# A change to a kernel

A Trainium2 kernel in raw Bass. Each change is traced through the code before it is run; then its result is given, and at the end why.

## The inputs

From the reference program:

~~~python
kernel_name = 'mk_decoder_postln_d1_seqx_r4_331bc4'
~~~

The reference program's inputs, by name, type and shape:

~~~text
x: float32 [16, 112, 1024]
ctx_4096: float32 [16, 375, 1024]
L0_attn_Wqkv: float32 [1024, 768]
L0_attn_bqkv: float32 [768]
L0_attn_Wo: float32 [256, 1024]
L0_attn_bo: float32 [1024]
L0_xattn_Wq: float32 [1024, 1024]
L0_xattn_bq: float32 [1024]
L0_xattn_Wk: float32 [1024, 1024]
L0_xattn_bk: float32 [1024]
L0_ffn_gate_qweight: int32 [128, 2752]
L0_ffn_gate_scales: float32 [8, 2752]
L0_ffn_gate_qzeros: int32 [8, 344]
L0_ffn_gate_g_idx: int32 [1024]
L0_ffn_up_qweight: int32 [128, 2752]
L0_ffn_up_scales: float32 [8, 2752]
L0_ffn_up_qzeros: int32 [8, 344]
L0_ffn_up_g_idx: int32 [1024]
L0_ffn_down_qweight: int32 [344, 1024]
L0_ffn_down_scales: float32 [21, 1024]
L0_ffn_down_qzeros: int32 [21, 128]
L0_ffn_down_g_idx: int32 [2752]
~~~

## The kernel

This version passes the check below. Parts that the changes do not touch are left out, as marked.

~~~python
from contextlib import ExitStack
import numpy as np
import concourse.bass as bass
from concourse import mybir
F32 = mybir.dt.float32
F16 = mybir.dt.float16
BF16 = mybir.dt.bfloat16
I32 = mybir.dt.int32
U32 = mybir.dt.uint32
ALU = mybir.AluOpType
ACT = mybir.ActivationFunctionType
AX = mybir.AxisListType
RMAX = bass.bass_isa.ReduceOp.max
P = 128
EPS = 1e-5
PASSES = ((0, 0), (0, 1), (1, 0))
def decoder_layer(nc, t_in, out):
    x_d, ctx_d = t_in["x"], t_in["ctx_4096"]
    NB, S, D = x_d.shape
# ... lines 20 to 24 left out
    KC = D // P
    HC = HD // P
    GB = 4
    NG = NB // GB
    TG = GB * S
    NT = NB * S
    NI = -(-FF // P)
    FP = NI * P
    LASTC = FF - (NI - 1) * P
    TT = NT // P
    HALF = 512
    CP = [min(P, CTX - c * P) for c in range(-(-CTX // P))]
# ... lines 37 to 39 left out
    NP = 4
    NF = NT // 2
    OPS = 7
# ... lines 43 to 49 left out
    h_d = nc.dram_tensor("h_scratch", (TT, P, NI, 2, P), F16).ap()
# ... lines 51 to 54 left out
    with ExitStack() as ctx:
# ... lines 56 to 59 left out
        ARENA = 203 * 1024
        arena = sb("arena", [P, ARENA // 4], F32)
        def carve(byte, shape, dt):
            size = {F32: 4, I32: 4, U32: 4, F16: 2, BF16: 2}[dt]
            n = int(np.prod(shape)) * size
            assert byte % 4 == 0 and n % 4 == 0 and byte + n <= ARENA, (byte, n)
            v = arena[:, byte // 4:(byte + n) // 4]
            if dt is not F32:
                v = v.bitcast(dt)
            if len(shape) == 2:
                v = v.rearrange("p (a b) -> p a b", b=shape[1])
            elif len(shape) == 3:
                v = v.rearrange("p (a b c) -> p a b c", b=shape[1], c=shape[2])
            elif len(shape) == 4:
                v = v.rearrange("p (a b c d) -> p a b c d", b=shape[1], c=shape[2], d=shape[3])
            return v
        at_x2t = 0
        at_tab = at_x2t + KC * NT * 4
        at_rest = at_tab + 4 * 2 * D + 2 * FP + 2 * 2 * D
# ... lines 79 to 88 left out
        x2t = carve(at_x2t, [2, KC, NT], F16)
        wk = carve(at_x2t, [KC, D], F32)
        wq = [carve(at_x2t + KC * D * 4 + i * KC * P * 4, [KC, P], F32) for i in range(2)]
# ... lines 92 to 133 left out
        flat = [t_in[f"L0_ffn_{m}_scales"].shape[0] * t_in[f"L0_ffn_{m}_scales"].shape[1] // P
# ... lines 135 to 151 left out
        sel_w = carve(at_xb + 2 * sum(NX) + 2, [FP], BF16)
        assert at_xb + 2 * sum(NX) + 2 + 2 * FP <= at_tab
        SUMS = KC * NT * 4
# ... lines 155 to 161 stand in the diff
        qw = [[carve(at_f + (s * 2 + m) * 4 * P, [P], U32) for m in range(2)] for s in range(2)]
        at_f += 16 * P
        wbuf_d = carve(at_f, [D], F32)
# ... lines 165 to 171 stand in the diff
        h_f = carve(at_f, [TG], F32)
        g_a = [carve(at_f + (1 + i) * TG * 4, [TG], F32) for i in range(2)]
        g_b, g_c, g_d = [carve(at_f + (3 + i) * TG * 4, [TG], F32) for i in range(3)]
        g_act = g_a[0]
        up_c = wf32[:, D:D + TG]
# ... lines 177 to 193 stand in the diff
        yf = [carve(at_x2t + (2 + i) * D * 4, [D], F32) for i in range(2)]
        ident = sb("ident", [P, P], F32)
        ones = sb("ones", [P, 1], F32)
# ... lines 197 to 205 left out
        bqc, bkc, v2, v2s, c0 = col("bqc", KC), col("bkc", KC), col("v2", KC), col("v2s", KC), col("c0")
# ... lines 207 to 223 left out
        psum = ctx.enter_context(nc.psum_tensor("psum", [P, 8 * 512], F32))
        bk = [psum[:, i * 512:(i + 1) * 512] for i in range(8)]
# ... lines 226 to 242 left out
        s_x1o = [sem(f"x1_parts_out{i}") for i in range(2)]; s_x1t = [sem(f"x1T_pair{q}_in") for q in range(NB // 2)]
# ... lines 244 to 260 left out
        s_wk = sem("wk_in"); s_wq = [sem(f"wq_in{i}") for i in range(2)]
# ... lines 262 to 277 left out
        s_z = sem("no_low_part"); s_wh = sem("weights_hi_ready"); s_wl = sem("weights_lo_ready")
# ... lines 279 to 285 left out
        s_pr, PR0 = s_qk, 2 * HC * NG
# ... lines 287 to 293 left out
        s_tt, TT0 = s_xs[0:2], 16 * NG
# ... lines 295 to 301 left out
        NGATHER = 3 * NI - 1
        def down_no(i):
            if isinstance(i, int) and i >= NI - 2:
                return NGATHER - NI + i
            return 3 * i + 4
        def is_last(i):
            return isinstance(i, int) and i == NI - 1
        def chunk_in(n, c):
            return (32 if c == CC - 1 else 16) * (n + 1)
        def known(n, limit):
            return isinstance(n, int) and n < limit
# ... lines 313 to 326 left out
        def _(dve):
# ... lines 328 to 335 left out
            def norm_stats(y, k, summed, first):
                n = y.shape[0]
                for h in range(2):
                    dve.wait_ge(summed, first + h)
                    dve.bn_stats(st[0:n, 6 * h:6 * h + 6], y[:, h * HALF:(h + 1) * HALF]).then_inc(s_st, 1)
# ... lines 341 to 345 left out
            def x1_lo(n, b):
                dve.wait_ge(s_x1h, n + 1)
                dve.scalar_tensor_tensor(x1p[0:S, b % 2, 1, :], yo[0:S, b % 2, :], XS, x1p[0:S, b % 2, 0, :],
                                         ALU.mult, ALU.subtract).then_inc(s_x1l, 1)
            def norm_apply(y, k, done):
                n = y.shape[0]
                dve.wait_ge(s_rstd, k + 1)
                dve.tensor_scalar(y, y, mv[0:n, 0:1], rstd[0:n, :], ALU.subtract, ALU.mult).then_inc(done, 1)
            def x_lo(g, places):
                for k in places:
                    c = KC - 1 - k
                    dve.wait_ge(s_xh, KC * g + k + 1)
                    dve.scalar_tensor_tensor(xtp[:, 1, c, :], bk[xt_bank[k % 4]][:, 0:TG], fx, xtp[:, 0, c, :],
                                             ALU.mult, ALU.subtract).then_inc(s_xl, 1)
# ... lines 360 to 388 left out
            def self_attention(g, more, beside=()):
# ... lines 390 to 419 left out
                for c in range(HC):
                    dve.wait_ge(s_oh, HC * g + c + 1)
                    dve.scalar_tensor_tensor(otp[:, 1, c, :], bk[3 - c][:, 0:TG], fo, otp[:, 0, c, :], ALU.mult,
                                             ALU.subtract).then_inc(s_ol, 1)
# ... lines 424 to 429 left out
                for b in range(GB):
# ... lines 431 to 435 left out
                    for h in range(2):
                        cols = slice(h * HALF, (h + 1) * HALF)
                        dve.wait_ge(s_w, 2 * n + h + 1)
                        dve.scalar_tensor_tensor(yo[0:S, b % 2, cols], bk[4 + 2 * (b % 2) + h][0:S, :], ko[0:S, :],
                                                 xr[0:S, b % 2, cols], ALU.mult, ALU.add).then_inc(s_y, 1)
# ... lines 441 to 567 left out
            for k in range(KC):
                c = KC - 1 - k
                dve.wait_ge(s_wph, k + 1)
                dve.scalar_tensor_tensor(wqp[:, c, 1, :], wqkv[:, c, :], fww[:, 0:1], wqp[:, c, 0, :], ALU.mult,
                                         ALU.subtract).then_inc(s_wpl, 1)
# ... lines 573 to 606 left out
            def context_largest(n):
                dve.wait_ge(s_cr, n + 1)
                dve.tensor_reduce(pwc, rows_of_max[0 if known(n, 2) else 1], AX.X, ALU.max).then_inc(s_cf, 1)
# ... lines 610 to 622 left out
            def context_lo(n, b, c):
                dve.wait_ge(s_ch, CC * n + c + 1)
                dve.scalar_tensor_tensor(cxp[b % 2][0:CP[c], c, 1, :], cx[0:CP[c], c, :], fc[0:CP[c], b:b + 1],
                                         cxp[b % 2][0:CP[c], c, 0, :], ALU.mult, ALU.subtract).then_inc(s_cl, 1)
# ... lines 627 to 632 left out
            def add_attended(n, b):
# ... lines 634 to 640 left out
                dve.wait_ge(s_yout[b % 2], 16 * NB // 2 + slot_fills(n, b))
                if not known(n, 2):
                    dve.wait_ge(s_lo, n - 1)
                for h in range(2):
                    cols = slice(h * HALF, (h + 1) * HALF)
                    dve.wait_ge(s_at, 2 * n + h + 1)
                    dve.scalar_tensor_tensor(y[:, cols], bk[6 + h][0:S, :], rc3[0:S, b:b + 1],
                                             xr3[0:S, b % 2, cols], ALU.mult, ALU.add).then_inc(s_y3, 1)
# ... lines 649 to 680 left out
            def largest_of_m(lo, hi, to):
                dve.wait_ge(s_me, 2 + hi)
# ... lines 683 to 716 left out
            for c in reversed(range(KC)):
                dve.wait_ge(s_mh, KC - c)
                dve.scalar_tensor_tensor(mp[:, c, 1, :], m32[:, c, :], fm, mp[:, c, 0, :], ALU.mult,
                                         ALU.subtract).then_inc(s_ml, 1)
# ... lines 721 to 731 left out
            def masked(q, kind, s, e):
                if kind < 2:
                    w = wf32[:, kind * D:(kind + 1) * D]
                    dve.wait_ge(s_qw[s], 32 * (e + 1))
                    if not isinstance(q, int) or q >= 2:
                        dve.wait_ge(s_wh, q - 1)
                        dve.wait_ge(s_wl, q - 1)
# ... lines 739 to 742 left out
                else:
                    w = wbuf_d
                    dve.wait_ge(s_qd, 16 * (NI + 1) if is_last(e) else 16 * (e + 1))
                    dve.tensor_scalar(w.bitcast(U32), w.bitcast(U32), nib.bitcast(U32), 15,
                                      ALU.logical_shift_right, ALU.bitwise_and).then_inc(s_dq, 1)
            def scaled(q, kind, done=None):
# ... lines 749 to 756 left out
                dve.tensor_tensor(w, w.bitcast(U32), zeros, ALU.subtract).then_inc(s_dq, 1)
                dve.wait_ge(s_dq, 2 * q + 2)
                dve.tensor_tensor(w, w, scales, ALU.mult).then_inc(s_wf if done is None else done, 1)
            def dequant(q, kind, s, e):
                masked(q, kind, s, e)
                scaled(q, kind)
            def weight_sums(q, j):
# ... lines 764 to 771 left out
                dve.tensor_tensor(s2, s1, g1, ALU.subtract).then_inc(s_cmb, 1)
                dve.wait_ge(s_cmb, count + 3)
                dve.tensor_tensor(s4, g2, s2, ALU.subtract).then_inc(s_wf, 1)
            def hidden_f32(i, p, up, gate):
                n = LASTC if is_last(i) else P
# ... lines 777 to 781 left out
            def hidden_lo(i, p):
                n = LASTC if is_last(i) else P
                t, u, first = half_of(p, i)
                if first:
                    dve.wait_ge(s_ho[u], 32 * (i + 1))
                dve.wait_ge(s_hh, 4 * i + p + 2)
                cols = slice(t * TG, (t + 1) * TG)
                dve.tensor_tensor(h_st[0:n, 1, cols], h_f[0:n, :], h_st[0:n, 0, cols], ALU.subtract).then_inc(s_hl, 1)
            def hidden(i, t):
                if is_last(i):
# ... lines 792 to 794 left out
                hidden_f32(i, t, up_c if is_last(i) else bk[2 + t % 2][:, 0:TG], g_act)
                hidden_lo(i, t)
            def sum_lo(p, i):
                dve.wait_ge(s_th, TH0 + 2 * p + 2 - i)
                dve.scalar_tensor_tensor(xabp[i][0:S, 1, :].rearrange("p (c q) -> p c q", c=KC),
                                         xab[i][0:S, :].rearrange("p (q c) -> p c q", c=KC), XF,
                                         xabp[i][0:S, 0, :].rearrange("p (c q) -> p c q", c=KC),
# ... lines 802 to 827 stand in the diff
                dve.wait_ge(s_ad, AD0 + 7 * v + k)
            def six(v, b, bank):
# ... lines 830 to 849 left out
            def mixed_chunk(i, s, e):
                q = 3 * i + 2
                last = known(i, NI)
                v = 2 * (i - NP)
# ... lines 854 to 873 left out
                dequant(down_no(i), 2, s, i)
# ... lines 875 to 883 left out
            dequant(0, 0, 0, 0)
            dequant(1, 1, 0, 0)
# ... lines 886 to 891 stand in the diff
            mixed_chunk(NI - 2, 0, NI // 2 - 1)
            chunk(NI - 1, 1, NI // 2 - 1, False)
            with dve.Fori(0, TT // 2) as e:
                for s in range(2):
# ... lines 896 to 898 left out
                    for c in range(2):
                        cols = slice(c * HALF, (c + 1) * HALF)
                        dve.wait_ge(s_d, 2 * tile + c + 1)
                        dve.scalar_tensor_tensor(yf[s][:, cols], bk[2 * s + c], inv_d, xf[s][:, cols],
# ... lines 903 to 906 left out
        def _(pool):
# ... lines 908 to 947 left out
            pool.wait_ge(s_wk, 48)
            pool.memset(acc_v, 0.0).then_inc(s_pv, 1)
            pool.tensor_tensor(pc, bqc, bkc, ALU.mult).then_inc(s_pv, 1)
# ... lines 951 to 954 left out
            def m_chunk(e, i):
                m = 2 * e + i
                pool.wait_ge(s_wq[i], 16 * (e + 1))
                pool.tensor_tensor(part.rearrange("p (c x) -> p c x", c=KC), wq[i],
                                   bkc.unsqueeze(2).to_broadcast([P, KC, P]), ALU.mult).then_inc(s_uc, 1)
                for k, w in enumerate((D // 2, D // 4, D // 8)):
                    pool.wait_ge(s_uc, 4 * m + k + 1)
                    to = part[:, 0:w] if w > P else acc_u[:, bass.ds(m * P, P)]
                    pool.tensor_tensor(to, part[:, 0:w], part[:, w:2 * w], ALU.add).then_inc(s_uc, 1)
                pool.wait_ge(s_uc, 4 * m + 4)
                pool.tensor_tensor(part, wk[:, bass.ds(m, 1), :].rearrange("p o d -> p (o d)"),
                                   bqc[:, bass.ds(m, 1)].to_broadcast([P, D]), ALU.mult).then_inc(s_pu, 1)
# ... lines 967 to 973 left out
            def g_lo(k, y, q):
                t = slice(q * 2 * S, (q + 1) * 2 * S)
                pool.wait_ge(s_ge, k + 1)
                pool.tensor_tensor(gtp[:, 1, y, t], g_f, gtp[:, 0, y, t], ALU.subtract).then_inc(s_gl, 1)
            def x2_lo(n):
                pool.wait_ge(s_hi, n + 1)
                pool.tensor_tensor(x2p[0:S, 1, :], x2f[0:S, :], x2p[0:S, 0, :], ALU.subtract).then_inc(s_lo, 1)
            def cross_attention(g, more):
                for b, n, has in batches(g, more):
                    if not known(n, 1):
                        inverse_std(NB + n - 1, S)
# ... lines 985 to 987 left out
                    if not known(n, 1):
# ... lines 989 to 999 left out
            def low_part_of_last(q):
                pool.wait_ge(s_wl, q)
                pool.memset(wds[1][LASTC:P, 1, :], 0.0).then_inc(s_z, 1)
                pool.wait_ge(s_z, 1)
                pool.wait_ge(s_wh, q + 1)
# ... lines 1005 to 1012 stand in the diff
                    ins = pool.tensor_tensor(wds[s][:, 1, :], wbuf_d, wds[s][:, 0, :], ALU.subtract)
                elif sums:
                    low_of_operands(s, 4, OPS)
# ... lines 1016 to 1018 left out
                ins.then_inc(s_wl, 1)
            for m in range(2):
                low_part(m, 0, m)
            inverse_std(2 * NB - 1, S)
            x2_lo(NB - 1)
            def row_sums(p):
                (one1, one2), (two1, two2) = [
                    [x[0:S, :].rearrange("p (q c) -> p q c", c=KC)[:, :, h * KC // 2:(h + 1) * KC // 2] for h in range(2)]
                    for x in xab]
                pool.wait_ge(s_tx, TX0 + 32 * (p + 1))
                pool.tensor_tensor(two2, two2, two1, ALU.subtract).then_inc(s_tb, 1)
                pool.tensor_tensor(two1, two1, one1, ALU.subtract).then_inc(s_tb, 1)
                pool.wait_ge(s_tb, TB0 + 4 * p + 2)
                pool.tensor_tensor(one1, two2, one1, ALU.add).then_inc(s_tb, 1)
                pool.wait_ge(s_tb, TB0 + 4 * p + 3)
# ... lines 1034 to 1041 stand in the diff
                    low_part_of_last(down_no(i))
                else:
                    low_part(down_no(i), s, 2)
            def mixed_chunk(i, s):
                low_part(3 * i + 2, 1 - s, 0)
                if not known(i, NI):
                    low_part(3 * i + 3, 1 - s, 1, True)
                low_part(down_no(i), s, 2)
            for i in range(NP):
                chunk(i, i % 2, True)
            with pool.Fori(NP // 2, NI // 2 - 1) as e:
# ... lines 1053 to 1059 left out
        def _(act):
            act.sem_inc(s_me, 2)
            def x_hi(g, places):
                for k in places:
                    act.wait_ge(s_xt, KC * g + k + 1)
                    act.activation(xtp[:, 0, KC - 1 - k, :], bk[xt_bank[k % 4]][:, 0:TG], ACT.Identity, scale=fx).then_inc(s_xh, 1)
            def x1_hi(n, b, filled):
                act.wait_ge(s_n, n + 1)
                act.wait_ge(s_x1o[b % 2], 16 * filled)
                act.activation(x1p[0:S, b % 2, 0, :], yo[0:S, b % 2, :], ACT.Identity, scale=XS).then_inc(s_x1h, 1)
            def self_attention(g, more):
# ... lines 1071 to 1077 left out
                if known(g, 1):
                    act.wait_ge(s_wf1, T["fwo"])
                    for c in range(HC):
                        act.activation(wop[:, c, 0, :], wo[:, c, :], ACT.Identity, scale=fww[:, 1:2]).then_inc(s_woh, 1)
# ... lines 1082 to 1088 left out
                for c in range(HC):
                    act.wait_ge(s_o, HC * g + c + 1)
                    act.activation(otp[:, 0, c, :], bk[3 - c][:, 0:TG], ACT.Identity, scale=fo).then_inc(s_oh, 1)
# ... lines 1092 to 1098 left out
            for k in range(KC):
# ... lines 1100 to 1102 left out
                act.activation(wqp[:, c, 0, :], wqkv[:, c, :], ACT.Identity, scale=fww[:, 0:1]).then_inc(s_wph, 1)
# ... lines 1104 to 1108 left out
            wq_v = t_in["L0_xattn_Wq"].rearrange("(p c) x -> p c x", c=KC)
            def m_chunk(e, i, more):
                act.wait_ge(s_m, 2 * e + i + 1)
                if more:
                    act.wait_ge(s_uc, 4 * (2 * e + i) + 1)
                    act.dma_start(wq[i], wq_v[:, :, bass.ds((2 * e + 2 + i) * P, P)]).then_inc(s_wq[i], 16)
                act.activation(m32[:, bass.ds(2 * e + i, 1), :].rearrange("p a b -> p (a b)"),
                               psum[:, i * 1024:(i + 1) * 1024], ACT.Identity).then_inc(s_me, 1)
# ... lines 1117 to 1129 left out
            def x2_hi(n, b):
                act.wait_ge(s_n, NB + n + 1)
# ... lines 1132 to 1139 left out
                act.activation(x2p[0:S, 0, :], x2f[0:S, :], ACT.Identity).then_inc(s_hi, 1)
# ... lines 1141 to 1174 left out
            act.activation(v2, bk[6][:, 0:KC], ACT.Identity)
            act.activation(c0[0:S, :], bk[6][0:S, KC:KC + 1], ACT.Identity).then_inc(s_v2e, 1)
            act.wait_ge(s_fs, T["fm"])
            act.wait_ge(s_me, KC + 2)
            for c in reversed(range(KC)):
                if c < KC - 2:
                    act.wait_ge(s_ml, KC - 2 - c)
                act.activation(mp[:, c, 0, :], m32[:, c, :], ACT.Identity, scale=fm).then_inc(s_mh, 1)
# ... lines 1183 to 1191 left out
            g_out(KC, 0, 1)
            cross_attention(0, True)
            with act.Fori(1, NG - 1) as g:
# ... lines 1195 to 1202 stand in the diff
                    if stored is not None:
                        act.wait_ge(s_wds[s], WS0 + 16 * stored)
                    act.activation(wds[s][:, 0, :], wbuf_d, ACT.Identity).then_inc(s_wh, 1)
                else:
                    high_of_operands(s, 2 * kind, 2 * kind + 2).then_inc(s_wh, 1)
            def silu(p, gate, n=P):
                act.activation(gate[0:n, :], gate[0:n, :], ACT.Silu, scale=inv_g[0:n, :]).then_inc(s_si, 1)
            def hidden_hi(i, p):
                n = LASTC if is_last(i) else P
                t, u, first = half_of(p, i)
                if first:
                    act.wait_ge(s_ho[u], 32 * (i + 1))
                act.wait_ge(s_hf, 4 * i + p + 3)
                act.activation(h_st[0:n, 0, t * TG:(t + 1) * TG], h_f[0:n, :], ACT.Identity).then_inc(s_hh, 1)
            def hidden(i, t):
                joint = is_last(i)
                n = LASTC if joint else P
                act.wait_ge(s_gp, 4 * (i if i < NP else NP) + t + 1)
                act.wait_ge(s_hf, 4 * i + t + 2)
                act.activation(g_act[0:n, :], bk[t % 2][0:n, 0:TG], ACT.Silu, scale=inv_g[0:n, :]).then_inc(s_si, 1)
                if joint:
                    act.activation(up_c[0:n, :], bk[t % 2][P - n:P, 0:TG], ACT.Identity).then_inc(s_uo, 1)
                hidden_hi(i, t)
            def sum_hi(p, i):
                act.wait_ge(s_tb, TB0 + 4 * p + 4 - 2 * i)
                if p:
                    act.wait_ge(s_tt[i], TT0 + 16 * p)
                act.activation(xabp[i][0:S, 0, :].rearrange("p (c q) -> p c q", c=KC),
                               xab[i][0:S, :].rearrange("p (q c) -> p c q", c=KC), ACT.Identity,
                               scale=XF).then_inc(s_th, 1)
            def high_sums(q, s):
                act.wait_ge(s_wf, q + 1)
                high_of_operands(s, 4, OPS)
                high_of_operands(s, 2, 4).then_inc(s_wh, 1)
            def chunk(i, s, more):
                q = 3 * i + 2
# ... lines 1239 to 1261 stand in the diff
                act.activation(g_a[b], bank[0], ACT.Identity).then_inc(s_cp, 1)
            def mixed_chunk(i, s, e):
                q = 3 * i + 2
                last = known(i, NI)
                v = 2 * (i - NP)
                first_copied(i, v, 0, mixed_banks(s, 0))
                high_part(q, 1 - s, 0)
# ... lines 1269 to 1278 left out
                high_part(down_no(i), s, 2, e)
# ... lines 1280 to 1285 left out
            for m in range(2):
                high_part(m, 0, m)
# ... lines 1288 to 1296 left out
        def _(pe):
            def transposed_rows(g, places):
                for k in places:
# ... lines 1300 to 1304 left out
                    for b in range(GB):
                        mm = pe.transpose(bk[xt_bank[k % 4]][:, b * S:(b + 1) * S], xs[0:S, b, KC - 1 - k::KC],
                                          ident[0:S, 0:S])
                    mm.then_inc(s_xt, 1)
            def product(out, pairs, last=None):
                for k, (a, r) in enumerate(pairs):
                    mm = pe.matmul(out, a, r, start=(k == 0), stop=(k == len(pairs) - 1))
                return mm
            pe.wait_ge(s_const, 4)
            def self_attention(g, more):
                pe.wait_ge(s_xl, KC * (g + 1))
                if known(g, 1):
                    for c in reversed(range(KC)):
                        pe.wait_ge(s_wpl, KC - c)
                        for f in range(2):
                            for w, a in PASSES:
                                mm = pe.matmul(bk[2 + f][:, 0:TG], wqp[:, c, w, f * P:(f + 1) * P], xtp[:, a, c, :],
                                               start=(c == KC - 1 and (w, a) == PASSES[0]),
                                               stop=(c == 0 and (w, a) == PASSES[-1]))
                            if c == 0:
                                mm.then_inc(s_qk, 1)
# ... lines 1326 to 1338 left out
                for b in range(GB):
                    t = slice(b * S, (b + 1) * S)
                    mm = product(bk[2][0:S, t], [(qkt[:, c, t], qkt[:, HC + c, t]) for c in range(HC)])
                mm.then_inc(s_s, 1)
                for b in range(1, GB):
                    mm = v_rows(b)
                    if b % 2:
                        mm.then_inc(s_v, 1)
                pe.wait_ge(s_p, g + 1)
                pe.wait_ge(s_ve, 2 * g + 1)
                for b in range(GB):
                    mm = pe.transpose(bk[4][0:S, b * S:(b + 1) * S], pr[0:S, b, :], ident[0:S, 0:S])
                mm.then_inc(s_pt, 1)
# ... lines 1352 to 1355 left out
                for c in range(HC):
                    for b in range(GB):
                        mm = product(bk[3 - c][:, b * S:(b + 1) * S],
                                     [(v_sb[0:S, b, c * P:(c + 1) * P], pt[0:S, b, :])])
                    mm.then_inc(s_o, 1)
# ... lines 1361 to 1386 left out
            pe.wait_ge(s_wk, 48)
            def m_chunk(e, i):
                pe.wait_ge(s_wq[i], 16 * (e + 1))
                pe.wait_ge(s_me, 2 * e + i + 1)
                for h in range(2):
                    mm = product(bk[2 * i + h], [(wq[i][:, c, :], wk[:, c, h * HALF:(h + 1) * HALF])
                                                 for c in range(KC)])
                mm.then_inc(s_m, 1)
# ... lines 1395 to 1412 left out
            for h in range(2):
                mm = pe.matmul(psum[0:S, 2048 + h * HALF:2048 + (h + 1) * HALF], ones[:].to_broadcast([P, S]),
                               acc_u[:, h * HALF:(h + 1) * HALF], start=True, stop=True)
            mm.then_inc(s_ub, 1)
# ... lines 1417 to 1429 left out
            def probs_t(n):
# ... lines 1431 to 1433 left out
                for r in range(CC):
                    mm = pe.transpose(bk[4][0:CP[r], r * P:r * P + S], sp_[0:S, r * P:r * P + CP[r]],
                                      ident[0:S, 0:S])
                mm.then_inc(s_pt3, 1)
# ... lines 1438 to 1463 left out
            for c in reversed(range(KC)):
                pe.wait_ge(s_ml, KC - c)
                for y in range(2):
                    for w, a in PASSES:
                        mm = pe.matmul(bk[2 + y][:, 0:2 * S], mp[:, c, w, y * P:(y + 1) * P], x1t[:, a, c, 0:2 * S],
                                       start=(c == KC - 1 and (w, a) == PASSES[0]),
                                       stop=(c == 0 and (w, a) == PASSES[-1]))
                    if c == 0:
                        mm.then_inc(s_g, 1)
# ... lines 1473 to 1480 left out
            def gather_strips(q, pieces):
                free_banks(q)
                for j in range(8):
                    r, k = j % 4, j // 4
                    rows_ = slice(32 * r, 32 * r + 32)
                    out = psum[:, 2048 + 512 * r + 256 * k:2048 + 512 * r + 256 * k + 256]
                    for m, table, lo, hi in pieces:
                        to, of = out, table[rows_, m, :]
                        if hi - lo < P:
                            to = out.rearrange("p (h c) -> p h c", h=2)[:, :, lo:hi]
                            of = of.rearrange("p (h c) -> p h c", h=2)[:, :, 0:hi - lo]
                        mm = pe.matmul(to, sel[m][rows_, k, :], of, start=True, stop=True)
                mm.then_inc(s_ga, 1)
# ... lines 1494 to 1499 left out
            def gather_down(q, i):
                pe.wait_ge(s_sc, 16 * (i + 1))
                free_banks(q)
                for h in range(2):
                    for k, base in enumerate((2048, 3072)):
                        rows_ = slice(64 * k, 64 * k + 64)
                        mm = pe.matmul(psum[:, base + h * HALF:base + (h + 1) * HALF], selc[rows_, :],
                                       tab_d[rows_, h * HALF:(h + 1) * HALF], start=True, stop=True)
                mm.then_inc(s_ga, 1)
            def chunk(i, s, e, more):
                pe.wait_ge(s_wl, max(3 * i, 1))
                joint = is_last(i)
                for t in range(4):
                    cols = slice(t * TG, (t + 1) * TG)
                    if t == 3:
                        pe.wait_ge(s_x2t, 16 * NB)
                    pe.wait_ge(s_hf, 4 * i + t + 1)
                    for m, done in ((0, s_gp), (1, s_up))[:1 if joint else 2]:
# ... lines 1518 to 1530 stand in the diff
                cols = slice(b * TG, (b + 1) * TG)
                if name in ("X11", "X21", "X22"):
                    k, t = "12".index(name[1]), "12".index(name[2])
                    return x2t[:, a, k * KC // 2 + c, t * NF + b * TG:t * NF + (b + 1) * TG]
                i, k = dict(T2=(0, 0), T4=(0, 1), T1=(1, 0), T3=(1, 1))[name]
# ... lines 1536 to 1542 stand in the diff
                for b in range(2):
                    v = 2 * (i - NP) + b
# ... lines 1545 to 1550 stand in the diff
                        if last:
                            gather_last(3 * i + 2, 1 - s, e + s)
                        else:
                            gather_gu(3 * i + 2, 0, 1 - s, e + s)
                        pe.wait_ge(s_wl, 3 * i + 1)
                    pe.wait_ge(s_ad, AD0 + 7 * v - 2)
                    seventh(bank[1], s, "S2", "T2", b)
                    if b == 1:
                        gather_down(down_no(i), i)
# ... lines 1560 to 1571 left out
            pe.wait_ge(s_y3, 2 * NB)
# ... lines 1573 to 1575 left out
            gather_gu(1, 1, 0, 0)
            pe.wait_ge(s_x2t, 16 * (NB - GB))
            for i in range(NP):
# ... lines 1579 to 1591 stand in the diff
                    pe.wait_ge(s_ht[1], 16)
                elif not known(tile, 2):
                    pe.wait_ge(s_ht[s], 16 * (e + s))
                for c in range(2):
                    if known(tile, 2):
                        pe.wait_ge(s_hf, 4 * NI + 2 if s or c else 4 * NI + 1)
                    else:
                        pe.wait_ge(s_y5, 2 * (tile - 2) + c + 1)
                    cols = slice(c * HALF, (c + 1) * HALF)
                    for i in range(NI):
# ... lines 1602 to 1610 stand in the diff
            for s in range(2):
                down_tile(s, s, 0)
            with pe.Fori(1, TT // 2) as e:
# ... lines 1614 to 1616 left out
        def _(sp):
            wqkv_v = t_in["L0_attn_Wqkv"].rearrange("(p c) f -> p c f", c=KC)
# ... lines 1619 to 1623 left out
            with nc.allow_non_contiguous_dma(reason="short bias columns"):
                sp.dma_start(bqk, t_in["L0_attn_bqkv"][0:2 * HD].rearrange("(c p) -> p c", p=P)).then_inc(s_bias, 16)
            sp.dma_start(vb_b, t_in["L0_attn_bqkv"][2 * HD:3 * HD].partition_broadcast(P)).then_inc(s_bias, 16)
            for m, name in enumerate(("gate", "up", "down")):
                sp.dma_start(s_all[:, at_fl[m]:at_fl[m + 1]], t_in[f"L0_ffn_{name}_scales"].rearrange(
                    "g n -> (g n)").rearrange("(p c) -> p c", p=P)).then_inc(s_tin[0], 16)
                zeros = t_in[f"L0_ffn_{name}_qzeros"].rearrange("g n -> (g n)").bitcast(U32)
                index = t_in[f"L0_ffn_{name}_g_idx"]
# ... lines 1632 to 1635 left out
                    sp.dma_start(qz[1], zeros.rearrange("(p c) -> p c", p=P)).then_inc(s_tin[0], 16)
                    sp.dma_start(x_int[1][0:64, :], index.rearrange("(p c) -> p c", p=64)).then_inc(s_tin[0], 16)
            sp.dma_start(wo, t_in["L0_attn_Wo"].rearrange("(c p) n -> p c n", p=P)).then_inc(s_wo, 16)
# ... lines 1639 to 1650 stand in the diff
                    sp.dma_start(xs[0:S, b, :], rows(x_rows, g * GB + b)).then_inc(s_xs[b], 16)
            def store_parts(n, s):
                sp.wait_ge(s_x1l, n + 1)
# ... lines 1654 to 1658 left out
            def self_attention(g, rows_next, more):
                if rows_next:
                    load_group(g + 2)
                for b in range(GB):
                    if more or b + 2 < GB:
                        sp.wait_ge(s_y, 2 * (g * GB + b + 1))
                        sp.dma_start(xr[0:S, b % 2, :], rows(x_rows, g * GB + b + 2)).then_inc(s_xr[b % 2], 16)
                    sp.wait_ge(s_n, g * GB + b + 1)
                    sp.dma_start(rows(x1_d, g * GB + b), yo[0:S, b % 2, :]).then_inc(s_yout[b % 2], 16)
# ... lines 1668 to 1673 stand in the diff
            sp.wait_ge(s_t, T["idx"])
            for m in range(2):
                sp.dma_start(idx_d[m * D:(m + 1) * D].rearrange("(p c) -> p c", p=P),
# ... lines 1677 to 1698 left out
            for i in range(2):
                sp.wait_ge(s_yout[i], 16 * (NB // 2 + 1))
# ... lines 1701 to 1723 left out
            for i in range(2):
                sp.wait_ge(s_x1o[i], 16 * (NB // 2 + 1))
# ... lines 1726 to 1741 left out
            def store_x2(n, s):
                sp.wait_ge(s_n, NB + n + 1)
# ... lines 1744 to 1748 left out
            def cross_attention(g, more):
                for b, n, has in batches(g, more):
# ... lines 1751 to 1765 left out
                    if not has(1):
                        sp.wait_ge(s_l, NB)
# ... lines 1768 to 1776 left out
            def load_chunk(i, s, w):
                for m, name in enumerate(("gate", "up")):
                    to = qw[s][m][:, 0:w] if w == P else qw[s][0][:, m * w:(m + 1) * w]
                    sp.dma_start(to, t_in[f"L0_ffn_{name}_qweight"][:, bass.ds(i * P, w)].bitcast(
                        U32)).then_inc(s_qw[s], 16)
                for r in range(4):
                    for lo, hi in ((0, 3 * GU), (3 * GU, 4 * GU)):
                        at = 0 if lo == 0 else P
                        sp.dma_start(tabc[s][32 * r + lo:32 * r + hi, :, at:at + w],
                                     tabr_d[:, lo:hi, bass.ds(i * P, w)].rearrange("m g c -> g m c")).then_inc(s_tc[s], 16)
# ... lines 1787 to 1790 left out
            def load_down(i, w):
                rows8 = t_in["L0_ffn_down_qweight"][bass.ds(i * (P // 8), w // 8), :]
                for at in range(0, P, w):
                    sp.dma_start(wbuf_d.bitcast(I32)[at:at + w, :], rows8.unsqueeze(1).to_broadcast([w // 8, 8, D])
                                 ).then_inc(s_qd, 16)
                sp.dma_start(selc, seld_d[bass.ds(i, 1)].rearrange("o q c -> q (o c)")).then_inc(s_sc, 16)
            def load_first_tile():
                sp.wait_ge(s_ho[0], 32 * NI)
                sp.dma_start(ht[0][:, 0:NI - 1], h_d[0, :, 0:NI - 1]).then_inc(s_h0, 16)
            def store_wd(i, s):
                sp.dma_start(wd_d[bass.ds(i, 1)].rearrange("o p x -> p (o x)"),
# ... lines 1802 to 1809 stand in the diff
                    sp.wait_ge(s_tl, TL0 + 2 * p)
                for i in range(2):
                    sp.dma_start(xab[i][0:S, :], rows(x2_d, p + i * NB // 2)).then_inc(s_tx, 16)
            def load_sums(p, i):
                sp.wait_ge(s_tl, TL0 + 2 * p + 2 - i)
                sp.dma_start_transpose(xsum[i].rearrange("p l k t -> p (l k) t")[:, :, p * S:(p + 1) * S],
                                       xabp[i][0:S, :, :].rearrange("p l d -> p (l d)")).then_inc(s_tt[i], 16)
            def store_h(i, u):
                half = slice(u * TT // 2, (u + 1) * TT // 2)
                for l in range(2):
                    of = h_st[:, l, u * NT // 2:(u + 1) * NT // 2].rearrange("p (t c) -> p t c", c=P)
                    to = h_d[half, :, bass.ds(i, 1), l, :].rearrange("t p o c -> p t (o c)")
                    if is_last(i):
                        of, to = of[0:LASTC], h_d[half, l * LASTC:(l + 1) * LASTC, NI - 1, 0, :].rearrange("t p c -> p t c")
                    sp.dma_start(to, of).then_inc(s_ho[u], 16)
            def chunk(i, s, w_down, w_next):
                parts = NGATHER - 1 if is_last(i) else 3 * i + 2
                sp.wait_ge(s_wf, parts)
                sp.wait_ge(s_wh, parts)
                sp.wait_ge(s_wl, parts)
                if 1 <= i < NI - 1:
                    store_wd(i - 1, 1 - s)
                load_down(i, w_down)
                if w_next:
# ... lines 1834 to 1859 stand in the diff
                sp.wait_ge(s_wh, parts)
                sp.wait_ge(s_wl, parts)
# ... lines 1862 to 1871 left out
            store_x2(NB - 1, (NB - 1) % 2)
            load_x2t(NB - 1)
            for i in range(2):
                sp.wait_ge(s_yout[i], 16 * (NB + 1))
            sp.wait_ge(s_selo, 16)
# ... lines 1877 to 1882 stand in the diff
            mixed_chunk(NI - 4, 0, P)
            mixed_chunk(NI - 3, 1, LASTC)
# ... lines 1885 to 1895 stand in the diff
                most = (2 * NI - 1) * P
                sp.dma_start(ht[s].rearrange("p i l c -> p (i l c)")[:, 0:most],
# ... lines 1898 to 1919 left out
_INS = ["x", "ctx_4096", "L0_attn_Wqkv", "L0_attn_bqkv", "L0_attn_Wo", "L0_attn_bo",
        "L0_xattn_Wq", "L0_xattn_bq", "L0_xattn_Wk", "L0_xattn_bk"] + [
    f"L0_ffn_{m}_{p}" for m in ("gate", "up", "down") for p in ("qweight", "scales", "qzeros", "g_idx")]
def kernel(**inputs):
# ... lines 1924 to 1928 left out
    arrays, t_in = {}, {}
    for name in _INS:
        a = _np.ascontiguousarray(inputs[name])
        arrays[f"in_{name}"] = a
        t_in[name] = nc.dram_tensor(f"in_{name}", a.shape, _mybir.dt.from_np(a.dtype), kind="ExternalInput").ap()
# ... lines 1934 to 1937 left out
~~~

## The check

Each version is built for the chip and then run in the instruction-level simulator with its race detector on. The run must end, and the outputs must be finite and agree with the reference within bounds. A version can fail by a data race, a semaphore race, a deadlock, NaN or inf, wrong values, a read of memory that it has not written, or a refusal by the build. The simulator fills memory that was never written with NaN and refuses most reads of bytes that still belong to an earlier tile.

## Change 1, to the kernel above

~~~diff
--- before.py
+++ after.py
@@ -155,7 +155,7 @@
         xsum = [carve(at_rest + i * SUMS // 2, [2, KC, NF], F16) for i in range(2)]
         at_f = at_rest + SUMS
         wgu = [None, None]
-        wgu[0] = carve(at_f, [2, 4 * OPS, P], F16)
+        wgu[0] = carve(at_f, [4 * OPS, 2, P], F16)
         at_f += OPS * 8 * P * 2
         wf32 = carve(at_f, [OPS * HALF], F32)
         at_f += OPS * HALF * 4
@@ -165,7 +165,8 @@
         at_f += 4 * D
         h_st = carve(at_f, [2, NT], F16)
         at_f += NT * 4
-        wgu[1] = carve(at_f, [2, 4 * OPS, P], F16)
+        wgu[1] = carve(at_f, [4 * OPS, 2, P], F16)
+        at_spare = at_f + 16 * D
         at_f += OPS * 8 * P * 2
         wds = [carve(at_f + i * 4 * D, [2, D], F16) for i in range(2)]
         at_f += 8 * D
@@ -177,17 +178,18 @@
         assert at_f + 6 * TG * 4 <= ARENA
         at_pair = at_tab + 28 * P + 2 * D
         xab = [carve(at_pair + i * 4 * D, [D], F32) for i in range(2)]
-        xabp = [carve(ARENA - 4 * D, [2, D], F16), carve(at_pair + 8 * D, [2, D], F16)]
+        xabp = [carve(at_spare, [2, D], F16), carve(at_pair + 8 * D, [2, D], F16)]
         assert at_pair + 12 * D <= at_rest
         NWT = 14
-        wdt = carve(at_rest, [NWT, 2, D], F16)
+        wdt = [carve(at_rest + (1 - k) * SUMS // 2, [NWT // 2, 2, D], F16) for k in range(2)]
         wdb = carve(at_x2t + 16 * D, [NI - 2 - NWT, 2, D], F16)
         assert NWT * 4 * D <= SUMS and 16 * D + (NI - 2 - NWT) * 4 * D <= at_tab
-        WD_GROUPS = ((0, 5), (5, 10), (10, NWT), (NWT, NWT + 3), (NWT + 3, NI - 2))
-        def wd_in(i):
-            if i >= NI - 2:
-                return wds[i % 2]
-            return wdt[:, i] if i < NWT else wdb[:, i - NWT]
+        WD_GROUPS = ((0, 4), (4, 7), (7, 11), (11, NWT), (NWT, NWT + 3), (NWT + 3, NI - 2))
+        def wd_in(lo, hi):
+            if lo >= NWT:
+                return wdb[:, lo - NWT:hi - NWT]
+            k, first = lo // (NWT // 2), lo // (NWT // 2) * (NWT // 2)
+            return wdt[k][:, lo - first:hi - first]
         ht = [carve(at, [NI, 2, P], F16) for at in (at_pair, at_rest + SUMS)]
         assert NI * 4 * P <= at_rest - at_pair and NI * 4 * P <= OPS * 8 * P * 2
         xf = [carve(at_x2t + i * D * 4, [D], F32) for i in range(2)]
@@ -802,26 +804,26 @@
                                          ALU.mult, ALU.subtract).then_inc(s_tl, 1)
             def chunk(i, s, e, more):
                 q = 3 * i + 2
+                if 1 <= i < NP:
+                    for k in (1, 0):
+                        sum_lo(2 * i - 1, k)
                 hidden(i, 0)
                 if more:
                     dequant(q, 0, 1 - s, e + s)
-                    sum_lo(2 * i, 1)
                 hidden(i, 1)
                 if more:
                     masked(q + 1, 1, 1 - s, e + s)
                     scaled(q + 1, 1, s_cmb if mixed(i + 1) else None)
                     if mixed(i + 1):
                         weight_sums(q + 1, i + 1)
-                    sum_lo(2 * i, 0)
-                if is_last(i):
-                    dequant(down_no(i), 2, s, i)
+                    for k in (1, 0):
+                        sum_lo(2 * i, k)
                 hidden(i, 2)
                 if not is_last(i):
                     dequant(down_no(i), 2, s, i)
-                    sum_lo(2 * i + 1, 1)
                 hidden(i, 3)
-                if not is_last(i):
-                    sum_lo(2 * i + 1, 0)
+                if is_last(i):
+                    dequant(down_no(i), 2, s, i)
             def product_in(v, k):
                 dve.wait_ge(s_pr, PR0 + 7 * v + k)
             def summed(v, k):
@@ -886,6 +888,8 @@
             normalise(NB - 1, (NB - 1) % 2)
             for i in range(NP):
                 chunk(i, i % 2, i // 2, True)
+            for k in (1, 0):
+                sum_lo(2 * NP - 1, k)
             with dve.Fori(NP // 2, NI // 2 - 1) as e:
                 for s in range(2):
                     mixed_chunk(2 * e + s, s, e)
@@ -1005,8 +1009,9 @@
                 pool.tensor_tensor(wds[1][0:LASTC, 1, :], wbuf_d[0:LASTC, :], wds[1][0:LASTC, 0, :],
                                    ALU.subtract).then_inc(s_wl, 1)
             def low_of_operands(s, lo, hi):
-                dst = wgu[s][:, :, lo * 4:hi * 4, :].rearrange("p l c n -> p l (c n)")
-                return pool.tensor_tensor(dst[:, 1, :], wf32[:, lo * HALF:hi * HALF], dst[:, 0, :], ALU.subtract)
+                dst = wgu[s][:, lo * 4:hi * 4, :, :]
+                return pool.tensor_tensor(dst[:, :, 1, :], wf32[:, lo * HALF:hi * HALF].rearrange("p (c n) -> p c n", n=P),
+                                          dst[:, :, 0, :], ALU.subtract)
             def low_part(q, s, kind, sums=False):
                 pool.wait_ge(s_wh, q + 1)
                 if kind == 2:
@@ -1034,8 +1039,8 @@
                 pool.tensor_tensor(one2, one2, one1, ALU.subtract).then_inc(s_tb, 1)
             def chunk(i, s, more):
                 if more:
+                    row_sums(2 * i)
                     low_part(3 * i + 2, 1 - s, 0)
-                    row_sums(2 * i)
                     low_part(3 * i + 3, 1 - s, 1, mixed(i + 1))
                     row_sums(2 * i + 1)
                 if is_last(i):
@@ -1195,8 +1200,8 @@
                 cross_attention(g, True)
             cross_attention(NG - 1, False)
             def high_of_operands(s, lo, hi):
-                return act.activation(wgu[s][:, 0, lo * 4:hi * 4, :].rearrange("p c n -> p (c n)"),
-                                      wf32[:, lo * HALF:hi * HALF], ACT.Identity)
+                return act.activation(wgu[s][:, lo * 4:hi * 4, 0, :],
+                                      wf32[:, lo * HALF:hi * HALF].rearrange("p (c n) -> p c n", n=P), ACT.Identity)
             def high_part(q, s, kind, stored=None):
                 act.wait_ge(s_wf, q + 1)
                 if kind == 2:
@@ -1239,23 +1244,23 @@
                 hidden(i, 0)
                 if more:
                     high_part(q, 1 - s, 0)
-                    sum_hi(2 * i, 1)
                 hidden(i, 1)
                 if more:
+                    for k in (1, 0):
+                        sum_hi(2 * i, k)
                     if mixed(i + 1):
                         high_sums(q + 1, 1 - s)
                     else:
                         high_part(q + 1, 1 - s, 1)
-                    sum_hi(2 * i, 0)
-                if is_last(i):
-                    high_part(down_no(i), s, 2, i // 2)
                 hidden(i, 2)
                 if not is_last(i):
                     high_part(down_no(i), s, 2, i // 2 if i > 1 else None)
-                    sum_hi(2 * i + 1, 1)
                 hidden(i, 3)
-                if not is_last(i):
-                    sum_hi(2 * i + 1, 0)
+                if is_last(i):
+                    high_part(down_no(i), s, 2, i // 2)
+                else:
+                    for k in (1, 0):
+                        sum_hi(2 * i + 1, k)
             def first_copied(i, v, b, bank):
                 act.wait_ge(s_pr, PR0 + 7 * v + 1)
                 act.wait_ge(s_hf, 4 * i + 2 * b)
@@ -1518,13 +1523,13 @@
                         if t == 0 and m == 1:
                             pe.wait_ge(s_wl, max(3 * i, 1) + 1)
                         product(bk[2 * m + t % 2][:, 0:TG],
-                                [(wgu[s][:, w, m * KC + c, :], x2t[:, a, c, cols])
+                                [(wgu[s][:, m * KC + c, w, :], x2t[:, a, c, cols])
                                  for c in range(KC) for w, a in PASSES]).then_inc(done, 1)
                     if t == 0 and more:
                         gather_gu(3 * i + 2, 0, 1 - s, e + s)
                     if t == 1 and more:
                         gather_gu(3 * i + 3, 1, 1 - s, e + s)
-                    if t == (1 if joint else 2):
+                    if t == (3 if joint else 2):
                         gather_down(down_no(i), i)
             WEIGHTS = dict(G1=0, G2=1, S3=2, U2=3, S1=4, S2=5, S4=6)
             def rows_operand(name, a, c, b):
@@ -1536,7 +1541,7 @@
                 return xsum[i][:, a, k * KC // 2 + c, cols]
             def seventh(out, s, weights, rows_, b):
                 at = 4 * WEIGHTS[weights]
-                product(out, [(wgu[s][:, w, at + c, :], rows_operand(rows_, a, c, b))
+                product(out, [(wgu[s][:, at + c, w, :], rows_operand(rows_, a, c, b))
                               for c in range(KC // 2) for w, a in PASSES]).then_inc(s_pr, 1)
             def mixed_chunk(i, s, e):
                 last = known(i, NI)
@@ -1545,6 +1550,9 @@
                     bank = mixed_banks(s, b)
                     if b == 0:
                         pe.wait_ge(s_wl, 3 * i)
+                    else:
+                        for k in range(2):
+                            pe.wait_ge(s_tt[k], TT0 + 8 * NB)
                     pe.wait_ge(s_ad, AD0 + 7 * v - 5)
                     seventh(bank[0], s, "G1", "X11", b)
                     if b == 0:
@@ -1579,13 +1587,12 @@
                 chunk(i, i % 2, i // 2, True)
             pe.wait_ge(s_hf, 4 * NP + 2)
             for i in range(2):
-                pe.wait_ge(s_tt[i], TT0 + 8 * NB)
+                pe.wait_ge(s_tt[i], TT0 + 4 * NB)
             with pe.Fori(NP // 2, NI // 2 - 1) as e:
                 for s in range(2):
                     mixed_chunk(2 * e + s, s, e)
             mixed_chunk(NI - 2, 0, NI // 2 - 1)
             chunk(NI - 1, 1, NI // 2 - 1, False)
-            pe.wait_ge(s_wl, NGATHER)
             pe.wait_ge(s_h0, 32)
             def down_tile(tile, s, e):
                 if known(tile, 2) and s == 1:
@@ -1602,9 +1609,12 @@
                         for k, (lo, hi) in enumerate(WD_GROUPS):
                             if known(tile, 1) and c == 0 and i == lo:
                                 pe.wait_ge(s_wdl[k], WL0 + 16)
+                        if known(tile, 1) and c == 0 and i == NI - 1:
+                            pe.wait_ge(s_wl, NGATHER)
+                        weights = wds[i % 2] if i >= NI - 2 else wd_in(i, i + 1)[:, 0]
                         passes = PASSES if i < NI - 1 else ((0, 0), (1, 0))
                         for w, a in passes:
-                            mm = pe.matmul(bk[2 * s + c], ht[s][:, i, a, :], wd_in(i)[:, w, cols],
+                            mm = pe.matmul(bk[2 * s + c], ht[s][:, i, a, :], weights[:, w, cols],
                                            start=(i == 0 and (w, a) == PASSES[0]),
                                            stop=(i == NI - 1 and (w, a) == passes[-1]))
                     mm.then_inc(s_d, 1)
@@ -1639,12 +1649,6 @@
             sp.dma_start(bo_b, t_in["L0_attn_bo"].partition_broadcast(P)).then_inc(s_bo, 16)
             for n in range(2):
                 sp.dma_start(xr[0:S, n, :], rows(x_rows, n)).then_inc(s_xr[n], 16)
-            sp.dma_start(bqc, t_in["L0_xattn_bq"].rearrange("(p c) -> p c", c=KC)).then_inc(s_wk, 16)
-            sp.dma_start(bkc, t_in["L0_xattn_bk"].rearrange("(p c) -> p c", c=KC)).then_inc(s_wk, 16)
-            sp.dma_start(wk, t_in["L0_xattn_Wk"].rearrange("(p c) y -> p c y", c=KC)).then_inc(s_wk, 16)
-            wq_v = t_in["L0_xattn_Wq"].rearrange("(p c) x -> p c x", c=KC)
-            for i in range(2):
-                sp.dma_start(wq[i], wq_v[:, :, i * P:(i + 1) * P]).then_inc(s_wq[i], 16)
             def load_group(g):
                 sp.wait_ge(s_xt, KC * g)
                 for b in range(GB):
@@ -1668,6 +1672,12 @@
                     if b or not known(g, 1):
                         store_parts(g * GB + b - 1, (b + 1) % 2)
             load_group(1)
+            sp.dma_start(bqc, t_in["L0_xattn_bq"].rearrange("(p c) -> p c", c=KC)).then_inc(s_wk, 16)
+            sp.dma_start(bkc, t_in["L0_xattn_bk"].rearrange("(p c) -> p c", c=KC)).then_inc(s_wk, 16)
+            sp.dma_start(wk, t_in["L0_xattn_Wk"].rearrange("(p c) y -> p c y", c=KC)).then_inc(s_wk, 16)
+            wq_v = t_in["L0_xattn_Wq"].rearrange("(p c) x -> p c x", c=KC)
+            for i in range(2):
+                sp.dma_start(wq[i], wq_v[:, :, i * P:(i + 1) * P]).then_inc(s_wq[i], 16)
             self_attention(0, True, True)
             with sp.Fori(1, NG - 2) as g:
                 self_attention(g, True, True)
@@ -1802,8 +1812,7 @@
                              wds[s].rearrange("p l d -> p (l d)")).then_inc(s_wds[s], 16)
             def load_wd(k):
                 lo, hi = WD_GROUPS[k]
-                to = wdt[:, lo:hi] if hi <= NWT else wdb[:, lo - NWT:hi - NWT]
-                sp.dma_start(to.rearrange("p i l d -> p i (l d)"),
+                sp.dma_start(wd_in(lo, hi).rearrange("p i l d -> p i (l d)"),
                              wd_d[lo:hi].rearrange("i p x -> p i x")).then_inc(s_wdl[k], 16)
             def load_pair(p):
                 if p:
@@ -1834,26 +1843,30 @@
                     load_chunk(i + 2, s, w_next)
                 if i < NP:
                     load_pair(2 * i)
-                    for k in (1, 0):
-                        load_sums(2 * i, k)
-                    load_pair(2 * i + 1)
+                    if i:
+                        for k in (1, 0):
+                            load_sums(2 * i - 1, k)
                 if is_last(i):
-                    sp.wait_ge(s_pr, PR0 + 14 * (NI - 1 - NP))
-                    load_first_tile()
                     for k in range(2):
                         sp.wait_ge(s_wds[k], WS0 + 16 * (NI // 2 - 1))
-                    for k in range(3):
-                        load_wd(k)
+                    sp.wait_ge(s_pr, PR0 + 14 * (NI - 1 - NP) - 3)
+                    load_wd(0)
+                    load_first_tile()
                 for u in range(2):
                     sp.wait_ge(s_hh, 4 * i + 2 * u + 3)
                     sp.wait_ge(s_hl, 4 * i + 2 * u + 3)
                     store_h(i, u)
+                    if u == 0 and i < NP:
+                        load_pair(2 * i + 1)
+                        for k in (1, 0):
+                            load_sums(2 * i, k)
                     if u == 0 and is_last(i):
                         sp.wait_ge(s_ho[0], 32 * (NI + 1))
                         sp.dma_start(ht[0][:, NI - 1, 0], h_d[0, :, NI - 1, 0]).then_inc(s_h0, 16)
-                if i < NP:
-                    for k in (1, 0):
-                        load_sums(2 * i + 1, k)
+                        load_wd(1)
+                        sp.wait_ge(s_pr, PR0 + 14 * (NI - 1 - NP))
+                        for k in range(2, 4):
+                            load_wd(k)
             def mixed_chunk(i, s, w_next):
                 parts = 3 * i + 2
                 sp.wait_ge(s_wf, parts)
@@ -1877,6 +1890,8 @@
             sp.wait_ge(s_x2t, 16 * NB)
             for i in range(NP):
                 chunk(i, i % 2, P, P)
+            for k in (1, 0):
+                load_sums(2 * NP - 1, k)
             with sp.Fori(NP // 2, NI // 2 - 2) as e:
                 for s in range(2):
                     mixed_chunk(2 * e + s, s, P)
@@ -1885,11 +1900,9 @@
             mixed_chunk(NI - 2, 0, 0)
             chunk(NI - 1, 1, LASTC, 0)
             sp.wait_ge(s_gp, 4 * (NP + 1))
-            for k in range(3, 5):
+            for k in range(4, 6):
                 load_wd(k)
             sp.wait_ge(s_hl, 4 * NI + 1)
-            sp.wait_ge(s_wl, NGATHER)
-            sp.wait_ge(s_wh, NGATHER)
             for u in range(2):
                 sp.wait_ge(s_ho[u], 32 * (NI + 1))
             def load_tile(tile, s):
~~~

### Trace

1. The diff, in order.
- `wgu[0]`, `wgu[1]`: layout becomes `[4 * OPS, 2, P]`. Same bytes.
- `at_spare = at_f + 16 * D`, taken at the start of `wgu[1]`. `xabp[0]` moves there from `ARENA - 4 * D`.
- `wdt` becomes two pieces of 7 entries, swapped against `xsum`. `WD_GROUPS` has six groups, and `wd_in(lo, hi)` returns a range.
- DVE `chunk`: the `sum_lo` calls move, odd pairs one chunk later. The last down dequant moves after `hidden(i, 3)`. There is a tail `sum_lo(2 * NP - 1, k)`.
- Pool: `low_of_operands` views; `row_sums(2 * i)` comes first.
- ACT: `high_of_operands` views; `sum_hi` and the last `high_part` move.
- PE: operand indices; the last `gather_down` moves to t == 3; the `s_tt` wait is split into 4·NB and 8·NB; the `s_wl` wait for NGATHER moves into `down_tile`.
- SP: the `s_wk`/`s_wq` loads move after `load_group(1)`. `load_wd`, `load_pair`, `load_sums` and the first-tile load are reordered. Two final waits are dropped.

2. Sizes. `HALF` = 512 with two halves gives D = 1024 and KC = 8. The assert `NWT * 4 * D <= SUMS` needs 57344 <= 32·NT, so NT >= 1792. The arena, in units of D bytes with NT = 1792 and NI = 22: x2t 56, tables 12 + 5.5, SUMS 56, wgu[0] 14, wf32 14, qw 2, wbuf_d 4, h_st 7, wgu[1] 14, wds 8, six TG rows 10.5. The total is 203, which is exactly `ARENA`. So S = 112, given NB = 16 (four `t` strips of TG cover NT).

3. wgu layout. ACT writes `wgu[s][:, lo * 4:hi * 4, 0, :]`, Pool writes index 1 in the same place, and PE reads `wgu[s][:, m * KC + c, w, :]` and `wgu[s][:, at + c, w, :]`. All agree. Source views are `(c n)` with n = 128, the same counts as the outputs. Pool touches SBUF only. This closes.

4. wdt. Each piece is 7·4096 = 28672 bytes, equal to SUMS // 2. `wdt[0]` lies on `xsum[1]`, `wdt[1]` on `xsum[0]`. Groups (0,4),(4,7) fall in piece 0 and (7,11),(11,14) in piece 1, and none crosses a boundary. `wd_in(i, i + 1)[:, 0]` has the old shape. `load_wd(0)` now goes at `PR0 + 14 * (NI - 1 - NP) - 3`, which is safe only if the last three products read no T1 or T3. The order of those products is in left-out lines, so this stays open.

5. Where does `xabp[0]` land? `wgu[1]` holds 28·2·128 F16 values = 14336 bytes = 14·D. The next carve is `wds = [carve(at_f + i * 4 * D, ...)]`, so relative to the start of `wgu[1]`, `wds[0]` is bytes 14336 to 18432 and `wds[1]` is 18432 to 22528. `at_spare` is byte 16384, and `xabp[0]` covers 16384 to 20480. Question: does it sit in unused `wgu[1]` space? It does not. A plain chunk's gate and up use 16·2·128·2 = 8192 bytes, so `wgu[1]`'s free part would be 8192 to 14336. `xabp[0]`'s high half (16384 to 18432) is exactly `wds[0][:, 1, :]`; its low half is exactly `wds[1][:, 0, :]`. The carve assert checks only the arena end, so the build does not object.

6. Are the users of those bytes ordered? Chunk i = 0, s = 0:
- ACT: `sum_hi(0, 0)` writes `xabp[0][0:S, 0, :]`, then later `high_part(down_no(0), 0, 2, None)` writes `wds[0][:, 0, :]` and increments `s_wh` to 5 (`down_no(0)` = 4).
- DVE: `sum_lo(0, 0)` writes `xabp[0][0:S, 1, :]` and increments `s_tl`.
- SP: after `store_h(0, 0)` it issues `load_pair(1)`, then `load_sums(0, 1)` and `load_sums(0, 0)`. The last is a transposing DMA that reads both halves of `xabp[0]` and increments `s_tt[0]`.
- Pool: `low_part(4, 0, 2)` does `pool.wait_ge(s_wh, q + 1)` and then `pool.tensor_tensor(wds[s][:, 1, :], wbuf_d, wds[s][:, 0, :], ALU.subtract)` over all 128 partitions.

7. Does anything put that Pool write after the DMA read? Pool's waits before it are `s_tx` at `TX0 + 32 * (p + 1)`, `s_tb` and `s_wh`. `s_tx` comes from `load_pair(1)`, which SP issues before the `load_sums` calls. `s_wh` comes from ACT, whose `high_part` kind 2 waits on `s_wf` and, only when `stored` is given, on `s_wds`; for i = 0 it is None. DVE's `s_wf` comes from the dequant, with no wait on `s_tt`. ACT's first wait on `s_tt[0]` guards `sum_hi(1, 0)`, later in its program. The DMA does not wait for Pool's fifth low part either: SP checks only `s_hh`, `s_hl` and `s_tl` there, and `hidden(0, 2)` precedes the down dequant. So a DMA read and a Pool write of the same bytes have no order.

8. A second pair. At the end of chunk 0, ACT runs `sum_hi(1, 0)`, which writes the bytes of `wds[0][:, 1, :]`. Its waits are `s_tb` at TB0 + 8, from `row_sums(1)`, and `s_tt[0]` at TT0 + 16. On Pool, `row_sums(1)` comes before `low_part(4, 0, 2)`, so neither wait covers that write. Two engines write the same bytes unordered. Were it ordered, the sum could still replace the low part of down weights 0 before `store_wd(0, 0)`, which SP issues in chunk 1, so values could be wrong as well.

9. Does the change in sum timing hold otherwise? SP in chunk 0 issues `load_pair(1)` once `s_tl` reaches TL0 + 2, and DVE has issued both `sum_lo(0, k)` before `hidden(0, 2)`. SP's `store_h(0, 0)` needs `s_hh` and `s_hl` >= 3; `hidden(0, 0)` and `hidden(0, 1)` are issued earlier and wait on none of it. Pool's `row_sums(1)` waits for that pair and DVE's dequant of down 0 does not. No cycle appears. Pair 7: ACT's `sum_hi(7, k)` ends chunk 3, then DVE's tail `sum_lo` and SP's tail `load_sums` follow. PE waits TT0 + 4·NB = 64 for the first half (pairs 0 to 3) and 128 before b = 1, matching `cols` for b. This closes.

10. Last chunk. PE gathers down at t == 3 and DVE dequantizes after `hidden(i, 3)`, with ACT after it too. PE's `s_wl` wait moves to i == NI - 1 of the first tile's first half. `wds[0]` at i = NI - 2 is read before it; down of NI - 2 has number NGATHER - 2, and SP waits for `s_wl` at NGATHER - 1 before the first-tile loads that PE's `s_h0` wait counts; the guard of the final gathers' banks depends partly on left-out lines (`free_banks`). It is not needed for the verdict.

11. Weighing. The overlap of `xabp[0]` with both `wds` buffers is definite from the carve arithmetic, and its unordered accesses come in the first FFN chunk, before any output can be compared. The lack of ordering does not depend on a schedule, so the race detector should report it first. Wrong values could be the consequence behind it. The forecast is a data race in SBUF.

Verdict before the run: it fails with a data race (chance of passing: 4 in 100).

### Result

The version failed with a data race.

~~~text
RaceCondition: Single-core race (core 0)
WRITE(arena) without proper synchronization with prior op READ(arena) that updates xs_in0 to 80, but this WRITE only waited on xs_in0 >= 64. The prior op is SDMA packets on HWDGE queue of SP (qSPDynamicHW) engines 0,1,2,3,4,5,6,7,8,9,10,11,12,13,14,15 (#326 on engine 0).
Prior Instruction I-11166 :  SP DmaTransposeAnt wait:S[wo_hi_ready]>=4 out=[dt.float16@arena_set+37632:[[103936, 128], [896, 16], [1, 112]]] in=[dt.float16@arena_set+95488:[[103936, 112], [1, 2048]]] tile_src_rows=16 tile_src_cols=128  update:S[xs_in0]+=16
Current Instruction I-3172 :  PL TensorTensor wait:S[weights_hi_ready]>=5 out=[dt.float16@arena_set+95488:[[103936, 128], [1, 1024]]] in=[dt.float32@arena_set+40832:[[51968, 128], [1, 1024]], dt.float16@arena_set+94464:[[103936, 128], [1, 1024]]] op=AluOpType.subtract  update:S[weights_lo_ready]++1
~~~

## Trying a fix

Steps 5 to 7 found this fault. `PL TensorTensor` I-3172 is `low_part(4, 0, 2)`, and `DmaTransposeAnt` I-11166 is `load_sums(0, 0)`; both start at 95488, while `wds[0]` starts at 94464. The slip is `16 * D`: sixteen operands take `8 * D` bytes. The same reuse also needs ACT to wait before chunk 5's sums.

~~~diff
--- before.py
+++ after.py
@@ -167,5 +167,5 @@
         at_f += NT * 4
         wgu[1] = carve(at_f, [4 * OPS, 2, P], F16)
-        at_spare = at_f + 16 * D
+        at_spare = at_f + 8 * D
         at_f += OPS * 8 * P * 2
         wds = [carve(at_f + i * 4 * D, [2, D], F16) for i in range(2)]
@@ -1272,4 +1272,5 @@
                 first_copied(i, v, 0, mixed_banks(s, 0))
                 high_part(q, 1 - s, 0)
+                act.wait_ge(s_tt[0], TT0 + 8 * NB)
                 act.wait_ge(s_ad, AD0 + 7 * v + 5)
                 silu(0, g_c)
~~~

`xabp[0]` now covers 8·D to 12·D of the 14·D bytes of `wgu[1]`, past all sixteen plain operands and short of `wds`. Mixed chunk 4 writes sums there for chunk 5; ACT's new wait puts them after pair 7's transpose, and Pool follows through `s_wh`. The loads for that wait need only chunk 3 and the tail `sum_lo`, so no cycle appears. Earlier tenants of those bytes and the order before `load_wd(0)` rest on left-out lines. Chance of passing: 77 in 100.

The patched version passed the check.

The pass confirms that moving `xabp[0]` off `wds` cures the reported race, in the simulator only (the patched version was not run on a chip). No run tested the ACT wait alone. "The same reuse also needs ACT to wait" guesses at left-out lines: PE already waits for `TT0 + 8 * NB` before b = 1, and left-out waits may already order ACT's sums. The moved buffer and the new sum timing stay.

## Why change 1 failed

The deciding rule is in the Trainium skill's DMA page: the full completion semaphore shows that a DMA has finished with its bytes, and nothing that Pool had waited for implied it here. Before the change `xabp[0]` stood at `ARENA - 4 * D`, away from `wds`, so the Pool write needed no such wait.

A chip would likely be harmed too: the transpose could read down-weight low parts as sums, or a later sum could overwrite weights (not run).

The trace in hindsight. The forecast was right, and by the true cause. Step 5 decided it, with 16384 against the end of `wgu[1]` at 14336. Step 7 then named the reported pair.

Step 9 has false numbers. It says "PE waits TT0 + 4·NB = 64" and "128 before b = 1". `TT0` is `16 * NG` = 64, so the waits are 128 and 192. The conclusion about pairs 0 to 3 stands.

Step 2 takes NI = 22 though the line that sets `FF` is left out. The message's addresses agree with it: element 37632 is byte 75264, which is `at_rest`.

Step 8's second pair was not reported. It rests on the same overlap, so the patched version lacks it. Steps 4 and 10 left doubts on left-out lines; the patched version's pass settles them for the simulator only.

To carry over. When a buffer moves into the supposed spare part of another, compare its start and end in bytes with the host's end and the next carve. If it runs over, each use of the shared bytes, by an engine or by a DMA, must be ordered against the other buffer's uses, and no write may replace a value that is still to be read. For a DMA, let that order rest, directly or through other waits, on its full completion count when a compute engine writes the bytes next.
